# A change to a kernel

A Trainium2 kernel in Tile for eight cores. Each change is traced through the code before it is run; then its result is given, and at the end why.

## The inputs

From the reference program:

~~~python
kernel_name = 'mk_xattn_seq_d1_seqx_r2_f32fa6'
~~~

The reference program's inputs, by name, type and shape, before any split over the cores:

~~~text
x: bfloat16 [2, 2048, 640]
ctx_768: bfloat16 [2, 128, 384]
L0_xattn_Wq: bfloat16 [640, 640]
L0_xattn_Wk: bfloat16 [384, 640]
L0_xattn_Wv: bfloat16 [384, 640]
L0_xattn_Wq_ca: bfloat16 [4, 640]
L0_xattn_Wk_ca: bfloat16 [384, 640]
L0_xattn_Wv_ca: bfloat16 [384, 640]
L0_xattn_Wout: bfloat16 [640, 640]
L0_xattn_b_out: bfloat16 [640]
~~~

## The kernel

This version passes the check below. Lines that stand in the diff are not repeated here, as marked.

~~~python
import ml_dtypes
import numpy as np
import concourse.bass as bass
import concourse.tile as tile
from concourse import mybir
from concourse.libnrt import (
    PhysicalAddress,
    get_dma_mask_from_physical,
    logical_to_physical_core_id,
)
BF = mybir.dt.bfloat16
F32 = mybir.dt.float32
ALU = mybir.AluOpType
ACTF = mybir.ActivationFunctionType
AX = mybir.AxisListType
GROUPS = [list(range(8))]
HEADS = 8
DH = 80
TOK = 512
# ... lines 20 to 25 stand in the diff
    return {
        "x": ("core_a", ("core_b", "hbm"), None),
        "ctx_768": ("core_a", None, None),
    }
def _tables():
    p = np.arange(128)
    ident = np.eye(128, dtype=np.float32)
    ch = 128 * np.arange(5)[None, :] + p[:, None]
# ... lines 34 to 49 stand in the diff
        j = r % 4
        for n in range(TOK):
            q = idx[512 * j + n] - WIN[j]
            if n < 256:
                e[r, q, 0, n] = 1
            elif q < 49:
                e[r, q, 1, n - 256] = 1
# ... lines 57 to 63 stand in the diff
    Wq, Wk, Wv = ins["L0_xattn_Wq"], ins["L0_xattn_Wk"], ins["L0_xattn_Wv"]
# ... lines 65 to 76 stand in the diff
        tc.psum_pool(name="big", bufs=2) as bigp,
        tc.psum_pool(name="mm", bufs=4) as mmp,
    ):
# ... lines 80 to 90 stand in the diff
        wo_sb = wp.tile([128, 5, 640], BF, name="wo_sb")
        wk_sb = wp.tile([128, 3, 640], BF, name="wk_sb")
        wv_sb = wp.tile([128, 3, 640], BF, name="wv_sb")
# ... lines 94 to 125 stand in the diff
        def mmt(name="mm"):
# ... lines 127 to 135 stand in the diff
                        jj = (r + dj) % 4
                        dst = PhysicalAddress.from_phys(
                            logical_to_physical_core_id(lg - r + (r // 4) * 4 + jj, arm.node_id_4), node_id=arm.node_id_4)
                        full = get_dma_mask_from_physical(arm.pa.phys, dst.phys)
                        cc.remote_dma(dst_of(r % 4), src, remote_sem=sem,
                                      pid=dst.pnc, routing_id=dst.rid, dma_engine_mask=full & (0xF << (4 * dj)))
# ... lines 142 to 226 stand in the diff
                    for c in range(3):
                        nc.tensor.matmul(ps[:, 32 * d:32 * d + 32], w_sb[:, c, 128 * d:128 * (d + 1)],
# ... lines 229 to 242 stand in the diff
                    nc.tensor.matmul(ps[:, 32 * k:32 * k + 32], wqT[:, d, 128 * k:128 * (k + 1)], k2b[:, d, :],
                                     start=(d == 0), stop=(d == 4))
            for k, hs in COMB:
                n = len(hs)
                nc.vector.tensor_tensor(
                    k2w[:, COFF[k]:COFF[k] + n, :],
# ... lines 249 to 323 stand in the diff
                nc.vector.tensor_tensor(sd[:], s2v, mx2[:].unsqueeze(2).to_broadcast([nq, 8, 4]), ALU.subtract)
                pe = wp.tile([nq, 8, 4], F32, name=f"pe{p}")
                nc.scalar.activation(pe[:], sd[:], ACTF.Exp, scale=SC)
                l2 = wp.tile([nq, 8], F32, name=f"l2{p}")
# ... lines 328 to 413 stand in the diff
                        dst = PhysicalAddress.from_phys(logical_to_physical_core_id(lg - r, arm.node_id_4), node_id=arm.node_id_4)
                        mask = get_dma_mask_from_physical(arm.pa.phys, dst.phys)
                        for t in tt:
                            cc.remote_dma(allo[:, t, r, :], osb[:, t, :], remote_sem=cc.sems[t],
                                          pid=dst.pnc, routing_id=dst.rid, dma_engine_mask=mask)
                    else:
                        total = sum(bin(get_dma_mask_from_physical(
# ... lines 421 to 448 stand in the diff
~~~

## The check

Each version is built for the chip and then run in the instruction-level simulator with its race detector on. The run must end, and the outputs must be finite and agree with the reference within bounds. A version can fail by a data race, a semaphore race, a deadlock, NaN or inf, wrong values, a read of memory that it has not written, or a refusal by the build. The simulator fills memory that was never written with NaN and refuses most reads of bytes that still belong to an earlier tile. Tile gives a tile its slot at its first write; tiles of one tag take their slots in the order in which the code first writes them, while other ready work may be reordered; a deadlock over slots is found when the kernel is built.

## Change 1, to the kernel above

~~~diff
--- before.py
+++ after.py
@@ -20,6 +20,7 @@
 SC = float(DH) ** -0.5
 WIN = [0, 95, 191, 287]
 NQS = [49, 48]
+BOUND = 15.0
 COMB = [(0, [0, 1]), (1, [1, 2, 3]), (2, [3, 4]), (3, [4, 5, 6]), (4, [6, 7])]
 COFF = [0, 2, 5, 7, 10]
 def input_shard_spec():
@@ -34,16 +35,18 @@
     m40 = (ch[:, :, None] // DH == np.arange(8)[None, None, :]).astype(np.float32)
     m32 = np.repeat(m40, 4, axis=2)
     hm = np.stack([m40[:, k, h] for k, hs in COMB for h in hs], axis=1)
-    hmask = ((p[:, None] % 32) // 4 == np.arange(8)[None, :]).astype(np.float32)
+    row = p % 32
+    head = np.where((row >= 1) & (row < 17), 4 * ((p // 32) % 2) + (row - 1) // 4, -1)
+    hmask = (head[:, None] == np.arange(8)[None, :]).astype(np.float32)
     sel = np.zeros((128, 128), np.float32)
     for c in range(128):
-        sel[c % 4, c] = 1
-    onesw = np.zeros((128, 128), np.float32)
-    onesw[::32] = 1
-    cst = np.concatenate([m32.reshape(128, 160), hmask, sel, onesw], axis=1)
-    selh = np.zeros((128, 8, 124), np.float32)
-    for h in range(8):
-        selh[h, h, :] = 1
+        if head[c] >= 0:
+            sel[(c % 32 - 1) % 4, c] = 1
+    sel32 = np.zeros((128, 32), np.float32)
+    for c in range(32):
+        sel32[c % 4, c] = 1
+    cst = np.concatenate([m32.reshape(128, 160), hmask, sel, sel32, np.ones((128, 1))], axis=1)
+    sc = np.concatenate([hm, (row == 0)[:, None]], axis=1).astype(np.float32)
     idx = np.linspace(0, 383, 2048).astype(np.int64)
     e = np.zeros((8, 49, 3, 256), np.float32)
     for r in range(8):
@@ -57,7 +60,7 @@
             else:
                 e[r, q - 49, 2, n - 256] = 1
     b = ml_dtypes.bfloat16
-    return ident.astype(b), cst.astype(b), hm.astype(np.float32), selh.reshape(128, 992).astype(b), e.reshape(8, 49, 768).astype(b)
+    return ident.astype(b), cst.astype(b), sc, e.reshape(8, 49, 768).astype(b)
 def kernel(tc, ins, outs):
     nc = tc.nc
     x, ctx = ins["x"], ins["ctx_768"]
@@ -65,12 +68,13 @@
     Wqca, Wkca, Wvca = ins["L0_xattn_Wq_ca"], ins["L0_xattn_Wk_ca"], ins["L0_xattn_Wv_ca"]
     Wo, bo = ins["L0_xattn_Wout"], ins["L0_xattn_b_out"]
     out = outs[0]
-    id_t, cst_t, sc_t, selh_t, e_t = _tables()
+    id_t, cst_t, sc_t, e_t = _tables()
     id_d = nc.inline_tensor(id_t, name="id_tab")
     cst_d = nc.inline_tensor(cst_t, name="cst_tab")
     sc_d = nc.inline_tensor(sc_t, name="sc_tab")
-    selh_d = nc.inline_tensor(selh_t, name="selh_tab")
     e_d = nc.inline_tensor(e_t, name="e_tab")
+    PE, ACT, DVE, POOL, SP = (mybir.EngineType.PE, mybir.EngineType.Activation, mybir.EngineType.DVE,
+                              mybir.EngineType.Pool, mybir.EngineType.SP)
     with (
         tc.sbuf_pool(name="w", bufs=1) as wp,
         tc.sbuf_pool(name="rot", bufs=2) as rp,
@@ -80,11 +84,11 @@
         pid = nc.sync.partition_id()
         x_sb = wp.tile([128, 4, 640], BF, name="x_sb")
         ident = wp.tile([128, 128], BF, name="ident")
-        cst = wp.tile([128, 424], BF, name="cst")
-        sct = wp.tile([128, 12], F32, name="sct")
-        selh = wp.tile([128, 8, 124], BF, name="selh")
+        cst = wp.tile([128, 329], BF, name="cst")
+        sct = wp.tile([128, 13], F32, name="sct")
         e_sb = wp.tile([49, 768], BF, name="e_sb")
         ctx_sb = wp.tile([128, 384], BF, name="ctx_sb")
+        ca_sb = wp.tile([4, 384], BF, name="ca_sb")
         cw = wp.tile([4, 97], BF, name="cw")
         wqca_sb = wp.tile([4, 640], BF, name="wqca_sb")
         wq_sb = wp.tile([128, 5, 640], BF, name="wq_sb")
@@ -94,32 +98,38 @@
         wkca_sb = wp.tile([128, 3, 640], BF, name="wkca_sb")
         wvca_sb = wp.tile([128, 3, 640], BF, name="wvca_sb")
         bo_sb = wp.tile([128, 640], BF, name="bo_sb")
+        def rows3(w):
+            return w[:, :].rearrange("(k p) d -> p k d", p=128)
         xv = x[0].rearrange("(t p) c -> p t c", p=128)
+        j = pid % 4
         nc.sync.dma_start(out=ident[:], in_=id_d[:, :])
+        nc.scalar.dma_start(out=wqca_sb[:], in_=Wqca[:, :])
+        nc.scalar.dma_start(out=ca_sb[:], in_=ctx[0, 124:128, :])
         for t in range(4):
             nc.sync.dma_start(out=x_sb[:, t], in_=xv[:, t])
-        nc.scalar.dma_start(out=wqca_sb[:], in_=Wqca[:, :])
-        j = pid % 4
-        nc.sync.dma_start(out=cst[:], in_=cst_d[:, :])
+        nc.scalar.dma_start(out=cst[:], in_=cst_d[:, :])
+        nc.scalar.dma_start(out=sct[:], in_=sc_d[:, :])
+        nc.sync.dma_start(out=wq_sb[:], in_=rows3(Wq))
+        nc.scalar.dma_start(out=ctx_sb[:], in_=ctx[0])
+        nc.sync.dma_start(out=wkca_sb[:], in_=rows3(Wkca))
         nc.sync.dma_start(out=cw[:], in_=ctx[0, 124:128, bass.ds(j * 287 // 3, 97)])
-        nc.sync.dma_start(out=wq_sb[:], in_=Wq[:, :].rearrange("(k p) d -> p k d", p=128))
-        nc.sync.dma_start(out=ctx_sb[:], in_=ctx[0])
-        nc.sync.dma_start(out=sct[:], in_=sc_d[:, :])
-        nc.sync.dma_start(out=wkca_sb[:], in_=Wkca[:, :].rearrange("(k p) d -> p k d", p=128))
         m32 = cst[:, 0:160].rearrange("p (k r) -> p k r", r=32)
         hmask = cst[:, 160:168]
         sel = cst[0:4, 168:296]
-        onesw = cst[:, 296:424]
-        nmt = wp.tile([128, 4, 128], BF, name="nmt")
+        sel32 = cst[0:4, 296:328]
+        ones = cst[:, 328:329]
+        warm = wp.tile([128, 512], BF, name="warm")
+        wqA = wp.tile([128, 5, 64], BF, name="wqA")
         xK = wp.tile([128, 4, 8, 33], BF, name="xK")
-        vaug = wp.tile([128, 8, 81], BF, name="vaug")
-        warm = wp.tile([128, 512], BF, name="warm")
+        Vm = wp.tile([128, 12, 128], BF, name="Vm")
+        nmz = wp.tile([128, 4, 128], BF, name="nmz")
         nc.gpsimd.memset(warm[:], 0.0)
-        nc.gpsimd.memset(nmt[:], 0.0)
+        nc.gpsimd.memset(wqA[:], 0.0)
         nc.gpsimd.memset(xK[:, :, :, 32:33], 1.0)
-        nc.gpsimd.memset(vaug[:, :, 80:81], 1.0)
-        gsb = wp.tile([128, 128], BF, name="gsb")
-        allG = wp.tile([128, 4, 128], BF, name="allG")
+        nc.gpsimd.memset(Vm[:], 0.0)
+        nc.gpsimd.memset(nmz[:], 0.0)
+        gsb = wp.tile([128, 257], BF, name="gsb")
+        allG = wp.tile([128, 4, 257], BF, name="allG")
         allK = wp.tile([128, 4, 4, 264], BF, name="allK")
         allo = wp.tile([128, 4, 8, 640], BF, name="allo")
         osb = wp.tile([128, 4, 640], BF, name="osb")
@@ -127,9 +137,10 @@
             return mmp.tile([128, 512], F32, name=name, tag="mm")
         def trp(name):
             return mmp.tile([128, 1024], BF, name=name, tag="mm")
-        with tc.collective(replica_groups=GROUPS, shared_outs=[allG[:], allK[:], allo[:]], sems=6) as cc:
+        with tc.collective(replica_groups=GROUPS, shared_outs=[allG[:], allK[:], allo[:]], sems=6) as cc, \
+                tc.manual_schedule(engines={PE, ACT, DVE}):
             def send4(dst_of, src, sem):
-                for arm in tc.SwitchCoreId([mybir.EngineType.Pool], n=128):
+                for arm in tc.SwitchCoreId([POOL], n=128):
                     lg = arm.logical
                     r = lg % 8
                     for dj in range(4):
@@ -142,85 +153,62 @@
             ps = mmt("warmps")
             for i in range(7):
                 nc.tensor.matmul(ps[:], warm[:, 0:128], warm[:], start=True, stop=True)
-            wqA = wp.tile([128, 5, 32], BF, name="wqA")
-            ps = mmt("wps")
-            for k in range(5):
-                nc.tensor.matmul(ps[:, 32 * k:32 * k + 32], wqca_sb[:, 128 * k:128 * (k + 1)], sel[:, 0:32], start=True, stop=True)
-            nc.vector.tensor_tensor(wqA[:], ps[:, 0:160].rearrange("p (k r) -> p k r", r=32), m32, ALU.mult)
             xT = wp.tile([128, 5, TOK], BF, name="xT")
-            gps = mmt("gps")
-            for t in range(4):
-                ts = slice(128 * t, 128 * (t + 1))
+            def x_transpose(t):
                 ps = trp("xT_ps")
                 for k in range(5):
                     nc.tensor.transpose(ps[:, 128 * k:128 * (k + 1)], x_sb[:, t, 128 * k:128 * (k + 1)], ident[:])
-                nc.vector.tensor_copy(xT[:, :, ts], ps[:, 0:640].rearrange("p (k n) -> p k n", n=128))
+                dst, src = xT[:, :, 128 * t:128 * (t + 1)], ps[:, 0:640].rearrange("p (k n) -> p k n", n=128)
+                if t % 2 == 0:
+                    nc.vector.tensor_copy(dst, src)
+                else:
+                    nc.scalar.copy(dst, src)
+            x_transpose(0)
+            x_transpose(1)
+            x_transpose(2)
+            ps = mmt("wps")
+            for k in range(5):
+                nc.tensor.matmul(ps[:, 32 * k:32 * k + 32], wqca_sb[:, 128 * k:128 * (k + 1)], sel32, start=True, stop=True)
+            nc.vector.tensor_tensor(
+                wqA[:].rearrange("p k (y r) -> p k y r", y=2)[:, :, :, 1:17],
+                ps[:, 0:160].rearrange("p (k y r) -> p k y r", k=5, y=2),
+                m32.rearrange("p k (y r) -> p k y r", y=2), ALU.mult)
+            x_transpose(3)
+            cps = mmt("cps")
+            nc.tensor.matmul(cps[:, 0:384], sel, ca_sb[:, :], start=True, stop=True)
+            cmax = wp.tile([128, 1], F32, name="cmax")
+            nc.vector.tensor_reduce(cmax[:], cps[:, 0:384], axis=AX.X, op=ALU.max, apply_absolute_value=True)
+            gps = mmt("gps")
             for k in range(5):
                 for t in range(4):
-                    nc.tensor.matmul(gps[32 * t:32 * t + 32, 0:128], wqA[:, k, :], xT[:, k, 128 * t:128 * (t + 1)],
-                                     start=(k == 0), stop=(k == 4), skip_group_check=True)
-            nc.vector.tensor_copy(gsb[:], gps[:, 0:128])
-            cps = mmt("cps")
+                    y = t % 2
+                    nc.tensor.matmul(gps[64 * y:64 * y + 64, 128 * (t // 2):128 * (t // 2) + 128], wqA[:, k, :],
+                                     xT[:, k, 128 * t:128 * (t + 1)], start=(k == 0 and t < 2), stop=(k == 4),
+                                     skip_group_check=True)
+            gmax = wp.tile([128, 1], F32, name="gmax")
+            nc.scalar.activation(gsb[:, 0:256], gps[:, 0:256], ACTF.Identity, bias=sct[:, 12:13])
+            nc.vector.tensor_reduce(gmax[:], gps[:, 0:256], axis=AX.X, op=ALU.max, apply_absolute_value=True)
+            nc.vector.tensor_scalar(gsb[:, 256:257], gmax[:], cmax[:], BOUND / SC, ALU.mult, ALU.is_gt)
+            send4(lambda s: allG[:, s, :], gsb[:], cc.sems[4])
+            cc.wait_inc(cc.sems[4], 16, acquire=[allG[:]], expected_ns=2500)
+            cps = mmt("cps2")
             nc.tensor.matmul(cps[:, 0:97], sel, cw[:, :], start=True, stop=True)
-            QB = []
-            q0 = 0
-            for p, nq in enumerate(NQS):
-                qb = wp.tile([128, 8 * nq], BF, name=f"QB{p}")
+            QB = [wp.tile([128, 8 * nq], BF, name=f"QB{p}") for p, nq in enumerate(NQS)]
+            def queries(p):
+                nq, q0 = NQS[p], 49 * p
                 nc.vector.tensor_tensor(
-                    qb[:].rearrange("p (h q) -> p h q", q=nq),
+                    QB[p][:].rearrange("p (h q) -> p h q", q=nq),
                     cps[:, q0:q0 + nq].unsqueeze(1).to_broadcast([128, 8, nq]),
                     hmask.unsqueeze(2).to_broadcast([128, 8, nq]), ALU.mult)
-                QB.append(qb)
-                q0 += nq
-            nc.vector.tensor_copy(wk_sb[0:1, 0, 0:1], QB[1][0:1, 0:1])
-            send4(lambda s: allG[:, s, :], gsb[:], cc.sems[4])
-            cc.wait_inc(cc.sems[4], 16, acquire=[allG[:]], expected_ns=2500)
-            nc.sync.dma_start(out=wk_sb[:], in_=Wk[:, :].rearrange("(k p) d -> p k d", p=128))
-            nc.sync.dma_start(out=selh[:].rearrange("p h k -> p (h k)"), in_=selh_d[:, :])
-            nc.sync.dma_start(out=wv_sb[:], in_=Wv[:, :].rearrange("(k p) d -> p k d", p=128))
-            nc.sync.dma_start(out=bo_sb[:], in_=bo[:].partition_broadcast(128))
-            nc.sync.dma_start(out=wo_sb[:], in_=Wo[:, :].rearrange("(k p) d -> p k d", p=128))
-            nc.sync.dma_start(out=wvca_sb[:], in_=Wvca[:, :].rearrange("(k p) d -> p k d", p=128))
-            nc.sync.dma_start(out=e_sb[:], in_=e_d[bass.ds(pid, 1), :, :].squeeze(0))
-            Gf = allG[:].rearrange("p s n -> p (s n)")
-            nmB = [wp.tile([128, 8 * nq], BF, name=f"nmB{p}") for p, nq in enumerate(NQS)]
-            def row_max(p):
-                qb, w = QB[p], 8 * NQS[p]
-                nmh = wp.tile([128, 3, 2], BF, name=f"nmh{p}")
-                nmm = wp.tile([128, 4], BF, name=f"nmm{p}")
-                for i in range(3):
-                    for half in range(2):
-                        ps = bigp.tile([128, 2, 512], F32, name="smax", tag="big")
-                        for tt in range(2):
-                            t = 2 * half + tt
-                            nc.tensor.matmul(ps[:, tt, :], qb[32 * t:32 * t + 32, 128 * i:128 * (i + 1)],
-                                             Gf[32 * t:32 * t + 32, :], start=True, stop=True)
-                        nc.vector.tensor_reduce(nmh[:, i, half:half + 1], ps[:].rearrange("p a b -> p (a b)"),
-                                                axis=AX.X, op=ALU.max, negate=True)
-                if w > 384:
-                    ps = mmt("smaxx")
-                    for t in range(4):
-                        nc.tensor.matmul(ps[32 * t:32 * t + 32, :], qb[32 * t:32 * t + 32, w - 32:w],
-                                         Gf[32 * t:32 * t + 32, :], start=True, stop=True)
-                    nc.vector.tensor_reduce(nmm[:, 3:4], ps[:], axis=AX.X, op=ALU.max, negate=True)
-                nc.vector.tensor_tensor(nmm[:, 0:3], nmh[:, :, 0], nmh[:, :, 1], ALU.min)
-                tps = mmt("nm_ps")
-                for i in range(4 if w > 384 else 3):
-                    nc.tensor.matmul(tps[:, 128 * i:128 * (i + 1)], nmm[:, i:i + 1].to_broadcast([128, 128]), ident[:],
-                                     start=True, stop=True)
-                nc.scalar.copy(nmB[p][:, 0:384], tps[:, 0:384])
-                if w > 384:
-                    n = w - 384
-                    nc.vector.tensor_reduce(
-                        nmB[p][:, 384:w], tps[:, 384:512].rearrange("p (t c) -> p c t", c=32)[:, 32 - n:32, :],
-                        axis=AX.X, op=ALU.min)
+            queries(0)
+            nc.vector.tensor_copy(wk_sb[0:1, 0, 0:1], QB[0][0:1, 0:1])
+            nc.sync.dma_start(out=wk_sb[:], in_=rows3(Wk))
+            nc.sync.dma_start(out=wv_sb[:], in_=rows3(Wv))
             ctxT = wp.tile([128, 3, 128], BF, name="ctxT")
-            ps = trp("ctx_ps")
-            for c in range(3):
-                nc.tensor.transpose(ps[:, 128 * c:128 * (c + 1)], ctx_sb[:, 128 * c:128 * (c + 1)], ident[:])
-            nc.scalar.copy(ctxT[:].rearrange("p c t -> p (c t)"), ps[:, 0:384])
             k2b = wp.tile([128, 5, 32], BF, name="k2b")
             v2b = wp.tile([128, 5, 32], BF, name="v2b")
+            wqT = wp.tile([128, 5, 640], BF, name="wqT")
+            k2w = wp.tile([128, 12, 32], BF, name="k2w")
             def char_proj(w_sb, dst):
                 ps = mmt("k2ps")
                 for d in range(5):
@@ -229,14 +217,40 @@
                                          ctxT[:, c, 124:128].unsqueeze(1).to_broadcast([128, 8, 4]),
                                          start=(c == 0), stop=(c == 2))
                 nc.vector.tensor_tensor(dst[:], ps[:, 0:160].rearrange("p (k r) -> p k r", r=32), m32, ALU.mult)
-            char_proj(wkca_sb, k2b)
-            wqT = wp.tile([128, 5, 640], BF, name="wqT")
-            for d in range(5):
+            def wq_transpose(d):
                 ps = trp("wqT_ps")
                 for k in range(5):
                     nc.tensor.transpose(ps[:, 128 * k:128 * (k + 1)], wq_sb[:, k, 128 * d:128 * (d + 1)], ident[:])
-                nc.scalar.copy(wqT[:, d, :], ps[:, 0:640])
-            k2w = wp.tile([128, 12, 32], BF, name="k2w")
+                if d % 2 == 0:
+                    nc.scalar.copy(wqT[:, d, :], ps[:, 0:640])
+                else:
+                    nc.vector.tensor_copy(wqT[:, d, :], ps[:, 0:640])
+            def x_char(t):
+                ps = mmt("xkps")
+                for k, hs in COMB:
+                    n = len(hs)
+                    nc.tensor.matmul(ps[:, 32 * hs[0]:32 * (hs[0] + n)], xT[:, k, 128 * t:128 * (t + 1)],
+                                     k2w[:, COFF[k]:COFF[k] + n, :].rearrange("p n r -> p (n r)"),
+                                     start=(k == 0), stop=(k == 4), skip_group_check=True)
+                dst, src = xK[:, t, :, 0:32], ps[:, 0:256].rearrange("p (h r) -> p h r", r=32)
+                if t % 2 == 0:
+                    nc.scalar.copy(dst, src)
+                else:
+                    nc.vector.tensor_copy(dst, src)
+            for d in range(2):
+                wq_transpose(d)
+            ps = trp("ctx_ps")
+            for c in range(3):
+                nc.tensor.transpose(ps[:, 128 * c:128 * (c + 1)], ctx_sb[:, 128 * c:128 * (c + 1)], ident[:])
+            nc.vector.tensor_copy(ctxT[:].rearrange("p c t -> p (c t)"), ps[:, 0:384])
+            for d in range(2, 5):
+                wq_transpose(d)
+            char_proj(wkca_sb, k2b)
+            queries(1)
+            fps = mmt("fps")
+            nc.tensor.matmul(fps[0:1, 0:4], ones, allG[:, :, 256], start=True, stop=True)
+            flag = wp.tile([1, 1], mybir.dt.int32, name="flag")
+            nc.vector.tensor_reduce(flag[:], fps[0:1, 0:4], axis=AX.X, op=ALU.max)
             ps = mmt("k2wps")
             for k in range(5):
                 for d in range(5):
@@ -249,75 +263,79 @@
                     ps[:, 32 * k:32 * k + 32].unsqueeze(1).to_broadcast([128, n, 32]),
                     sct[:, COFF[k]:COFF[k] + n].unsqueeze(2).to_broadcast([128, n, 32]), ALU.mult)
             for t in range(4):
-                ps = mmt("xkps")
-                for k, hs in COMB:
-                    n = len(hs)
-                    nc.tensor.matmul(ps[:, 32 * hs[0]:32 * (hs[0] + n)], xT[:, k, 128 * t:128 * (t + 1)],
-                                     k2w[:, COFF[k]:COFF[k] + n, :].rearrange("p n r -> p (n r)"),
-                                     start=(k == 0), stop=(k == 4), skip_group_check=True)
-                nc.scalar.copy(xK[:, t, :, 0:32], ps[:, 0:256].rearrange("p (h r) -> p h r", r=32))
-            row_max(0)
+                x_char(t)
+            nc.vector.tensor_copy(wo_sb[0:1, 0, 0:1], xK[0:1, 3, 0, 0:1])
             send4(lambda s: allK[:, s], xK[:].rearrange("p t h r -> p t (h r)"), cc.sems[5])
             cc.wait_inc(cc.sems[5], 16, acquire=[allK[:]], expected_ns=4500)
-            KT = wp.tile([128, 5, 124], BF, name="KT")
-            KTm = wp.tile([128, 12, 124], BF, name="KTm")
-            for d, hs in COMB:
-                ps = mmt("ktps")
-                for c in range(3):
-                    nc.tensor.matmul(ps[:, 0:124], wk_sb[:, c, 128 * d:128 * (d + 1)], ctxT[:, c, 0:124],
-                                     start=(c == 0), stop=(c == 2))
-                nc.scalar.copy(KT[:, d, :], ps[:, 0:124])
-                for i, h in enumerate(hs):
-                    nc.gpsimd.tensor_scalar(KTm[:, COFF[d] + i, :], KT[:, d, :], sct[:, COFF[d] + i:COFF[d] + i + 1], None, ALU.mult)
-            QT = wp.tile([128, 5, TOK], BF, name="QT")
-            for d in range(5):
-                ps = mmt("qps")
-                for k in range(5):
-                    nc.tensor.matmul(ps[:], wq_sb[:, k, 128 * d:128 * (d + 1)], xT[:, k, :], start=(k == 0), stop=(k == 4))
-                nc.scalar.copy(QT[:, d, :], ps[:])
-            for half in range(2):
-                ps = mmt("vps")
-                for c in range(3):
-                    nc.tensor.matmul(ps[0:124, 0:320], ctxT[:, c, 0:124], wv_sb[:, c, 320 * half:320 * (half + 1)],
-                                     start=(c == 0), stop=(c == 2))
-                nc.scalar.copy(vaug[0:124, 4 * half:4 * half + 4, 0:80],
-                               ps[0:124, 0:320].rearrange("p (h d) -> p h d", d=80))
-            def char_attn(p):
-                qb, nq = QB[p], NQS[p]
+            nc.sync.dma_start(out=bo_sb[:], in_=bo[:].partition_broadcast(128))
+            nc.sync.dma_start(out=wo_sb[:], in_=rows3(Wo))
+            nc.sync.dma_start(out=wvca_sb[:], in_=rows3(Wvca))
+            nc.sync.dma_start(out=e_sb[:], in_=e_d[bass.ds(pid, 1), :, :].squeeze(0))
+            def group(y, c):
+                return slice(64 * y + 32 * c, 64 * y + 32 * c + 32)
+            def row_max(p):
+                qb, w = QB[p], 8 * NQS[p]
+                tiles = [(0, 128), (128, 256), (256, 384)] + ([(w - 128, w)] if w > 384 else [])
+                nmh = wp.tile([128, 4, 4], BF, name=f"nmh{p}")
+                tps = trp("nm_ps")
+                for i, (lo, hi) in enumerate(tiles):
+                    types = [c for c in range(2) if lo < (c + 1) * w // 2 and hi > c * w // 2]
+                    for y in range(2):
+                        ps = bigp.tile([128, 2, 512], F32, name="smax", tag="big")
+                        for a in range(4):
+                            for c in types:
+                                nc.tensor.matmul(ps[:, a // 2, 256 * (a % 2):256 * (a % 2) + 256], qb[group(y, c), lo:hi],
+                                                 allG[group(y, c), a, 0:256], start=(a % 2 == 0 and c == types[0]),
+                                                 stop=(a % 2 == 1 and c == types[-1]), skip_group_check=True)
+                        nc.vector.tensor_reduce(nmh[:, i, y:y + 1], ps[:].rearrange("p a b -> p (a b)"),
+                                                axis=AX.X, op=ALU.max, negate=True)
+                    nc.vector.tensor_tensor(
+                        nmz[:, i, :].rearrange("p (g r) -> p g r", g=4)[:, :, 0:1],
+                        nmh[:, i, 0:1].unsqueeze(1).to_broadcast([128, 4, 1]),
+                        nmh[:, i, 1:2].unsqueeze(1).to_broadcast([128, 4, 1]), ALU.min)
+                    nc.tensor.transpose(tps[:, 128 * i:128 * (i + 1)], nmz[:, i, :], ident[:])
+                nc.vector.tensor_tensor(qb[:, 0:384], tps[:, 0:384], qb[:, 0:384], ALU.add)
+                if w > 384:
+                    nc.vector.tensor_tensor(qb[:, 384:w], tps[:, 512 - (w - 384):512], qb[:, 384:w], ALU.add)
+            bad = nc.values_load(flag[0:1, 0:1], engines=(PE, DVE), min_val=0, max_val=128)
+            with tc.If(bad > 0):
+                row_max(0)
+                row_max(1)
+            PT = [wp.tile([128, 16, 8 * nq], BF, name=f"PT{p}") for p, nq in enumerate(NQS)]
+            S2 = {}
+            def p_step(p, i):
+                nq = NQS[p]
                 w = 8 * nq
-                PT = wp.tile([128, 16, w], BF, name=f"PT{p}")
-                s2 = mmt(f"s2ps{p}")
-                for s in range(4):
-                    for a in range(2):
-                        ps = bigp.tile([128, 2, 512], F32, name="sT", tag="big")
-                        for tt in range(2):
-                            t = 2 * a + tt
-                            nc.tensor.matmul(ps[:, tt, 0:w], allG[32 * t:32 * t + 32, s, :], qb[32 * t:32 * t + 32, :],
-                                             start=True, stop=False)
-                        for tt in range(2):
-                            t = 2 * a + tt
-                            nc.tensor.matmul(ps[:, tt, 0:w], onesw[32 * t:32 * t + 32, :], nmB[p][32 * t:32 * t + 32, :],
-                                             start=False, stop=True)
-                        kt = 4 * s + 2 * a
-                        nc.scalar.activation(PT[:, kt:kt + 2, :], ps[:, :, 0:w], ACTF.Exp, scale=SC)
-                        for tt in range(2):
-                            for h in range(8):
-                                first = s == 0 and a == 0 and tt == 0 and h == 0
-                                last = s == 3 and a == 1 and tt == 1 and h == 7
-                                nc.tensor.matmul(s2[0:nq, 33 * h:33 * h + 33], PT[:, kt + tt, nq * h:nq * (h + 1)],
-                                                 allK[:, s, 2 * a + tt, 33 * h:33 * h + 33],
-                                                 start=first, stop=last, skip_group_check=True)
-                return s2
-            def merge(p, s2):
+                s, tp = divmod(i, 2)
+                ps = bigp.tile([128, 2, 512], F32, name="sT", tag="big")
+                for c in range(2):
+                    for y in range(2):
+                        nc.tensor.matmul(ps[:, y, c * w // 2:(c + 1) * w // 2], allG[group(y, c), s, 128 * tp:128 * tp + 128],
+                                         QB[p][group(y, c), c * w // 2:(c + 1) * w // 2],
+                                         start=(c == 0), stop=(c == 1), skip_group_check=True)
+                nc.scalar.activation(PT[p][:, 2 * i:2 * i + 2, :], ps[:, :, 0:w], ACTF.Exp, scale=SC)
+            def s2_step(p, i):
                 nq = NQS[p]
-                R = s2[0:nq, 0:264].rearrange("p (h r) -> p h r", r=33)
+                s, tp = divmod(i, 2)
+                if i == 0:
+                    S2[p] = mmt(f"s2ps{p}")
+                for y in range(2):
+                    for h in range(8):
+                        nc.tensor.matmul(S2[p][0:nq, 33 * h:33 * h + 33], PT[p][:, 2 * i + y, nq * h:nq * (h + 1)],
+                                         allK[:, s, 2 * tp + y, 33 * h:33 * h + 33],
+                                         start=(i == 0 and y == 0 and h == 0), stop=(i == 7 and y == 1 and h == 7),
+                                         skip_group_check=True)
+            P2 = {}
+            def merge(p):
+                nq = NQS[p]
+                R = S2[p][0:nq, 0:264].rearrange("p (h r) -> p h r", r=33)
                 rl = wp.tile([nq, 8], F32, name=f"rl{p}")
                 nc.vector.reciprocal(rl[:], R[:, :, 32])
                 Rn = wp.tile([nq, 8, 32], F32, name=f"Rn{p}")
                 nc.vector.tensor_tensor(Rn[:], R[:, :, 0:32], rl[:].unsqueeze(2).to_broadcast([nq, 8, 32]), ALU.mult)
-                S2 = wp.tile([nq, 32], F32, name=f"S2{p}")
-                nc.vector.tensor_reduce(S2[:], Rn[:].rearrange("p h r -> p r h"), axis=AX.X, op=ALU.add)
-                s2v = S2[:].rearrange("p (h t) -> p h t", t=4)
+                s2 = wp.tile([nq, 32], F32, name=f"S2{p}")
+                nc.vector.tensor_reduce(s2[:], Rn[:].rearrange("p h r -> p r h"), axis=AX.X, op=ALU.add)
+                s2v = s2[:].rearrange("p (h t) -> p h t", t=4)
                 mx2 = wp.tile([nq, 8], F32, name=f"mx2{p}")
                 nc.vector.tensor_reduce(mx2[:], s2v, axis=AX.X, op=ALU.max)
                 sd = wp.tile([nq, 8, 4], F32, name=f"sd{p}")
@@ -328,86 +346,113 @@
                 nc.vector.tensor_reduce(l2[:], pe[:], axis=AX.X, op=ALU.add)
                 rl2 = wp.tile([nq, 8], F32, name=f"rl2{p}")
                 nc.vector.reciprocal(rl2[:], l2[:])
-                P2 = wp.tile([nq, 4, 32], BF, name=f"P2{p}")
-                nc.vector.tensor_tensor(P2[:].rearrange("p g (h t) -> p g h t", t=4),
+                P2[p] = wp.tile([nq, 4, 32], BF, name=f"P2{p}")
+                nc.vector.tensor_tensor(P2[p][:].rearrange("p g (h t) -> p g h t", t=4),
                                         pe[:].unsqueeze(1).to_broadcast([nq, 4, 8, 4]),
                                         rl2[:].unsqueeze(1).unsqueeze(3).to_broadcast([nq, 4, 8, 4]), ALU.mult)
-                return P2[:].rearrange("p g r -> p (g r)")
-            nmT = wp.tile([128, TOK], BF, name="nmT")
-            PM = wp.tile([128, 8, TOK], BF, name="PM")
-            hsT = wp.tile([128, 4, 640], BF, name="hsT")
-            def main_half(p):
-                hs2 = slice(256 * p, 256 * (p + 1))
-                tps = trp("nmt_ps")
-                for t in (2 * p, 2 * p + 1):
-                    ts = slice(128 * t, 128 * (t + 1))
-                    for half in range(2):
-                        ps = mmt("sps")
-                        todo = [(k, [h for h in hs if h // 4 == half]) for k, hs in COMB]
-                        todo = [(k, hs) for k, hs in todo if hs]
-                        for i, (k, hs) in enumerate(todo):
-                            o = COFF[k] + COMB[k][1].index(hs[0])
-                            n = len(hs)
-                            c0 = 124 * (hs[0] - 4 * half)
-                            nc.tensor.matmul(ps[:, c0:c0 + 124 * n], QT[:, k, ts],
-                                             KTm[:, o:o + n, :].rearrange("p n k -> p (n k)"),
-                                             start=(i == 0), stop=(i == len(todo) - 1), skip_group_check=True)
-                        nc.vector.tensor_reduce(nmt[:, t, 4 * half:4 * half + 4],
-                                                ps[:, 0:496].rearrange("p (h k) -> p h k", k=124),
-                                                axis=AX.X, op=ALU.max, negate=True)
-                    nc.tensor.transpose(tps[:, ts], nmt[:, t, :], ident[:])
-                nc.vector.tensor_copy(nmT[:, hs2], tps[:, hs2])
-                for h0 in range(0, 8, 2):
-                    ps = mmt("stps")
-                    n = 0
-                    for h in (h0, h0 + 1):
-                        po = ps[0:124, 256 * (h - h0):256 * (h - h0) + 256]
-                        for k, o in [(k, COFF[k] + hs.index(h)) for k, hs in COMB if h in hs]:
-                            nc.tensor.matmul(po, KTm[:, o, :], QT[:, k, hs2], start=(n == 0), stop=False, skip_group_check=True)
-                            n += 1
-                        nc.tensor.matmul(po, selh[:, h, :], nmT[:, hs2], start=False, stop=(h > h0), skip_group_check=True)
-                    nc.scalar.activation(PM[0:124, h0:h0 + 2, hs2], ps[0:124, :].rearrange("p (h n) -> p h n", n=256),
-                                         ACTF.Exp, scale=SC)
-                for t in (2 * p, 2 * p + 1):
-                    ts = slice(128 * t, 128 * (t + 1))
-                    hs_t = rp.tile([128, 8, 80], BF, name="hs_t", tag="hs")
-                    rc = rp.tile([128, 8], F32, name="rc", tag="rc")
-                    for half in range(2):
-                        ps = mmt("avps")
-                        for hh in range(4):
-                            h = 4 * half + hh
-                            nc.tensor.matmul(ps[:, 81 * hh:81 * hh + 81], PM[0:124, h, ts], vaug[0:124, h, :], start=True, stop=True)
-                        pv = ps[:, 0:324].rearrange("p (h d) -> p h d", d=81)
-                        nc.vector.reciprocal(rc[:, 4 * half:4 * half + 4], pv[:, :, 80])
-                        nc.vector.tensor_tensor(hs_t[:, 4 * half:4 * half + 4, :], pv[:, :, 0:80],
-                                                rc[:, 4 * half:4 * half + 4].unsqueeze(2).to_broadcast([128, 4, 80]), ALU.mult)
-                    hflat = hs_t[:].rearrange("p h d -> p (h d)")
-                    hps = trp("hsT_ps")
-                    for k in range(5):
-                        nc.tensor.transpose(hps[:, 128 * k:128 * (k + 1)], hflat[:, 128 * k:128 * (k + 1)], ident[:])
-                    nc.vector.tensor_copy(hsT[:, t, :], hps[:, 0:640])
+            P2x = wp.tile([128, TOK], BF, name="P2x")
+            def expand(p):
+                terms = [(0, 0)] if p == 0 else [(0, 1), (1, 2)]
+                ps = mmt("p2ps")
+                for i, (pp, c) in enumerate(terms):
+                    nq = NQS[pp]
+                    nc.tensor.matmul(ps[:, 0:256], P2[pp][:].rearrange("p g r -> p (g r)"), e_sb[0:nq, 256 * c:256 * c + 256],
+                                     start=(i == 0), stop=(i == len(terms) - 1))
+                nc.scalar.copy(P2x[:, 256 * p:256 * (p + 1)], ps[:, 0:256])
+            KTm = wp.tile([128, 12, 124], BF, name="KTm")
+            QT = wp.tile([128, 5, TOK], BF, name="QT")
+            vsb = wp.tile([128, 640], BF, name="vsb")
+            PMt = wp.tile([128, 4, 8, 128], BF, name="PMt")
+            hsT = wp.tile([128, 5, TOK], BF, name="hsT")
+            vs = wp.tile([128, 640], BF, name="vs")
+            def k_proj(d):
+                hs = COMB[d][1]
+                n = len(hs)
+                ps = mmt("ktps")
+                for c in range(3):
+                    nc.tensor.matmul(ps[:, 0:124], wk_sb[:, c, 128 * d:128 * (d + 1)], ctxT[:, c, 0:124],
+                                     start=(c == 0), stop=(c == 2))
+                nc.vector.tensor_tensor(
+                    KTm[:, COFF[d]:COFF[d] + n, :], ps[:, 0:124].unsqueeze(1).to_broadcast([128, n, 124]),
+                    sct[:, COFF[d]:COFF[d] + n].unsqueeze(2).to_broadcast([128, n, 124]), ALU.mult)
+            def q_proj(d):
+                ps = mmt("qps")
+                for k in range(5):
+                    nc.tensor.matmul(ps[:], wq_sb[:, k, 128 * d:128 * (d + 1)], xT[:, k, :], start=(k == 0), stop=(k == 4))
+                nc.vector.tensor_scalar(QT[:, d, :], ps[:], SC, None, ALU.mult)
+            def v_proj(half):
+                ps = mmt("vps")
+                for c in range(3):
+                    nc.tensor.matmul(ps[0:124, 0:320], ctxT[:, c, 0:124], wv_sb[:, c, 320 * half:320 * (half + 1)],
+                                     start=(c == 0), stop=(c == 2))
+                nc.vector.tensor_copy(vsb[0:124, 320 * half:320 * (half + 1)], ps[0:124, 0:320])
+            def v_place():
+                for k, hs in COMB:
+                    for i, h in enumerate(hs):
+                        lo, hi = max(80 * h, 128 * k), min(80 * h + 80, 128 * k + 128)
+                        nc.gpsimd.tensor_copy(Vm[0:124, COFF[k] + i, lo - 128 * k:hi - 128 * k], vsb[0:124, lo:hi])
+            PS = {}
+            def scores(t):
+                ts = slice(128 * t, 128 * (t + 1))
+                nb = rp.tile([128, 8], F32, name="nb", tag="nb")
+                l = rp.tile([128, 8], F32, name="l", tag="l")
+                rc = rp.tile([128, 8], F32, name="rc", tag="rc")
+                pm = PS[t] = rp.tile([128, 8, 124], BF, name="pm", tag="pm")
+                for half in range(2):
+                    ps = mmt("sps")
+                    todo = [(k, [h for h in hs if h // 4 == half]) for k, hs in COMB]
+                    todo = [(k, hs) for k, hs in todo if hs]
+                    for i, (k, hs) in enumerate(todo):
+                        o = COFF[k] + COMB[k][1].index(hs[0])
+                        n = len(hs)
+                        c0 = 124 * (hs[0] - 4 * half)
+                        nc.tensor.matmul(ps[:, c0:c0 + 124 * n], QT[:, k, ts],
+                                         KTm[:, o:o + n, :].rearrange("p n k -> p (n k)"),
+                                         start=(i == 0), stop=(i == len(todo) - 1), skip_group_check=True)
+                    nc.vector.tensor_reduce(nb[:, 4 * half:4 * half + 4], ps[:, 0:496].rearrange("p (h k) -> p h k", k=124),
+                                            axis=AX.X, op=ALU.max, negate=True)
+                    for hh in range(4):
+                        h = 4 * half + hh
+                        nc.scalar.activation(pm[:, h, :], ps[:, 124 * hh:124 * hh + 124], ACTF.Exp, bias=nb[:, h:h + 1],
+                                             accum_out=l[:, h:h + 1])
+                nc.vector.reciprocal(rc[:], l[:])
+                nc.vector.tensor_tensor(pm[:], pm[:], rc[:].unsqueeze(2).to_broadcast([128, 8, 124]), ALU.mult)
+            def p_transpose(t):
+                ps = trp("pmT_ps")
+                for h in range(8):
+                    nc.tensor.transpose(ps[0:124, 128 * h:128 * (h + 1)], PS[t][:, h, :], ident[:])
+                nc.vector.tensor_copy(PMt[0:124, t].rearrange("p h n -> p (h n)"), ps[0:124, :])
+            def heads_out(p):
+                for ks in ((0, 1), (2, 3), (4,)):
+                    ps = mmt("avps")
+                    for i, k in enumerate(ks):
+                        hs = COMB[k][1]
+                        for n, h in enumerate(hs):
+                            nc.tensor.matmul(ps[:, 256 * i:256 * i + 256], Vm[0:124, COFF[k] + n, :],
+                                             PMt[0:124, 2 * p:2 * p + 2, h, :], start=(i == 0 and n == 0),
+                                             stop=(i == len(ks) - 1 and n == len(hs) - 1), skip_group_check=True)
+                    nc.scalar.copy(hsT[:, ks[0]:ks[0] + len(ks), 256 * p:256 * p + 256],
+                                   ps[:, 0:256 * len(ks)].rearrange("p (k n) -> p k n", n=256))
             xb = wp.tile([128, 4, 640], F32, name="xb")
-            for t in range(4):
+            def residual(t):
                 nc.gpsimd.tensor_tensor(xb[:, t, :], x_sb[:, t, :], bo_sb[:], ALU.add)
-            P2x = wp.tile([128, TOK], BF, name="P2x")
-            vs = wp.tile([128, 640], BF, name="vs")
-            def final(p, expand):
-                ps = mmt("p2ps")
-                for i, (lhsT, e) in enumerate(expand):
-                    nc.tensor.matmul(ps[:, 0:256], lhsT, e, start=(i == 0), stop=(i == len(expand) - 1))
-                nc.scalar.copy(P2x[:, 256 * p:256 * (p + 1)], ps[:, 0:256])
-                for t in (2 * p, 2 * p + 1):
-                    for half in range(2):
-                        cs = slice(320 * half, 320 * (half + 1))
-                        ps = mmt("ops")
-                        for k in range(5):
-                            nc.tensor.matmul(ps[:, 0:320], hsT[:, t, 128 * k:128 * (k + 1)], wo_sb[:, k, cs], start=(k == 0), stop=False)
-                        nc.tensor.matmul(ps[:, 0:320], P2x[:, 128 * t:128 * (t + 1)], vs[:, cs], start=False, stop=True)
-                        nc.vector.tensor_tensor(osb[:, t, cs], ps[:, 0:320], xb[:, t, cs], ALU.add)
+            def v_char(half):
+                ps = mmt("vsps")
+                for k in (0, 4, 1, 2, 3):
+                    g = k % 4
+                    nc.tensor.matmul(ps[32 * g:32 * g + 32, 0:320], v2b[:, k, :], wo_sb[:, k, 320 * half:320 * (half + 1)],
+                                     start=(k < 4), stop=(k != 0))
+                nc.scalar.copy(vs[:, 320 * half:320 * (half + 1)], ps[:, 0:320])
+            def project(t, half):
+                ts, cs = slice(128 * t, 128 * (t + 1)), slice(320 * half, 320 * (half + 1))
+                ps = mmt("ops")
+                for k in range(5):
+                    nc.tensor.matmul(ps[:, 0:320], hsT[:, k, ts], wo_sb[:, k, cs], start=(k == 0), stop=False)
+                nc.tensor.matmul(ps[:, 0:320], P2x[:, ts], vs[:, cs], start=False, stop=True)
+                nc.vector.tensor_tensor(osb[:, t, cs], ps[:, 0:320], xb[:, t, cs], ALU.add)
             ov = out.rearrange("b (j t p) c -> p t (b j) c", t=4, p=128)
-            def gather(p):
-                tt = (2 * p, 2 * p + 1)
-                for arm in tc.SwitchCoreId([mybir.EngineType.Pool], n=128):
+            def gather(tt):
+                for arm in tc.SwitchCoreId([POOL], n=128):
                     lg = arm.logical
                     r = lg % 8
                     if r != 0:
@@ -421,28 +466,72 @@
                             logical_to_physical_core_id(lg + s, arm.node_id_4), arm.pa.phys)).count("1") for s in range(1, 8))
                         for t in tt:
                             cc.wait_inc(cc.sems[t], total, acquire=[allo[:, t]])
-                for arm in tc.SwitchCoreId([mybir.EngineType.SP], n=128):
+                for arm in tc.SwitchCoreId([SP], n=128):
                     if arm.logical % 8 == 0:
                         for t in tt:
                             nc.sync.dma_start(out=ov[:, t, 0, :], in_=osb[:, t, :])
                             nc.sync.dma_start(out=ov[:, t, 1:8, :], in_=allo[:, t, 1:8, :])
+            p_step(0, 0)
+            p_step(0, 1)
+            for d in range(5):
+                k_proj(d)
+            p_step(0, 2)
+            q_proj(0)
+            p_step(0, 3)
+            q_proj(1)
+            p_step(0, 4)
+            q_proj(2)
+            p_step(0, 5)
+            q_proj(3)
+            p_step(0, 6)
+            q_proj(4)
+            p_step(0, 7)
+            v_proj(0)
+            v_proj(1)
+            v_place()
+            for t in range(4):
+                residual(t)
+            scores(0)
+            for i in range(4):
+                s2_step(0, i)
+            scores(1)
+            for i in range(4, 8):
+                s2_step(0, i)
+            merge(0)
+            p_step(1, 0)
+            p_step(1, 1)
+            p_transpose(0)
+            p_step(1, 2)
+            p_transpose(1)
+            p_step(1, 3)
+            heads_out(0)
             char_proj(wvca_sb, v2b)
-            s2a = char_attn(0)
-            main_half(0)
-            row_max(1)
-            s2b = char_attn(1)
-            main_half(1)
-            for half in range(2):
-                ps = mmt("vsps")
-                for k in (0, 4, 1, 2, 3):
-                    g = k % 4
-                    nc.tensor.matmul(ps[32 * g:32 * g + 32, 0:320], v2b[:, k, :], wo_sb[:, k, 320 * half:320 * (half + 1)],
-                                     start=(k < 4), stop=(k != 0))
-                nc.scalar.copy(vs[:, 320 * half:320 * (half + 1)], ps[:, 0:320])
-            with tc.high_priority(600):
-                P2a = merge(0, s2a)
-                final(0, [(P2a, e_sb[0:49, 0:256])])
-            gather(0)
-            P2b = merge(1, s2b)
-            final(1, [(P2a, e_sb[0:49, 256:512]), (P2b, e_sb[0:48, 512:768])])
-            gather(1)
+            v_char(0)
+            v_char(1)
+            expand(0)
+            p_step(1, 4)
+            project(0, 0)
+            project(0, 1)
+            p_step(1, 5)
+            project(1, 0)
+            project(1, 1)
+            p_step(1, 6)
+            gather((0, 1))
+            scores(2)
+            p_step(1, 7)
+            for i in range(4):
+                s2_step(1, i)
+            scores(3)
+            for i in range(4, 8):
+                s2_step(1, i)
+            p_transpose(2)
+            merge(1)
+            p_transpose(3)
+            heads_out(1)
+            expand(1)
+            project(2, 0)
+            project(2, 1)
+            gather((2,))
+            project(3, 0)
+            project(3, 1)
+            gather((3,))
~~~

### Trace

1. Hunks, in the diff's order.
- Tables: `hmask`, `sel` rebuilt; `sel32`, a ones column and `BOUND` added; `cst` is 329 wide, `sct` 13, `selh` gone.
- Loads: `ca_sb` added, queues reordered. `wqA` [128,5,64], `Vm` and `nmz` are zeroed; `gsb` and `allG` have 257 columns.
- `manual_schedule` for PE, ACT, DVE; projections to G repacked as 64-row blocks; a flag column in `gsb`.
- Row maximum moved under `tc.If(bad > 0)`; `nmB` is replaced by row 0 of each 32-row group of `QB`.
- `p_step` and `s2_step` replace `char_attn`; two groups of one `y` write one bank of `big`.
- Main attention: `scores`, `p_transpose`, `heads_out`; tags `nb`, `l`, `rc`, `pm`, two slots each.
- The tail is interleaved; `gather` is called for t 0 and 1, then 2, then 3.

2. Table widths: 160+8+128+32+1 = 329, and the slices 160:168, 168:296, 296:328 and 328:329 cover them. `hm` has 12 columns, and `(row == 0)` makes 13. Closed.

3. Do the rows agree? Partition 64y+32c+row has head 4c+(row-1)//4 and char (row-1)%4 for row 1 to 16. `wqA` column 32c+1+r takes m32 column 16c+r, head 4c+r//4, and its weights come through `sel32`, char r%4. Both sides agree. Columns 0 and 17 to 31 stay at the memset's zero.

4. G bank: at k=0, t=0 starts rows 0-63, cols 0:128; t=1 starts rows 64-127; t=2 writes rows 0-63, cols 128:256 with start false. The start of t=0 cleared the whole bank on quadrants 0 and 1, so t=2 overwrites. At k=2 everything accumulates; at k=4 it ends. All have K=128, so one row tile. Then `Identity` with bias `sct[:, 12:13]` puts 1 in row 0 of each group. ACT and DVE both read `gps`, but same-bank accesses of two engines in one tensor are serialized by Tile.

5. Flag: `gmax*cmax > BOUND/SC` gives 0 or 1; `ones` sums at most 128 rows, inside `max_val=128`. Unflagged rows bound each term at 15 after scaling, and four chars give at most 60, so Exp stays finite in fp32 and bf16. Column 256 is written before `send4`, and `wait_inc` acquires `allG` before the reads.

6. Can the fixed order deadlock over `mm`'s four slots? `cps2` lives from its matmul to `queries(1)`, across the `wqT_ps`, `ctx_ps` and `k2ps` tiles, each released by its reader earlier in program order. One held slot leaves three from the free pool. The passing code held `s2a` across `main_half(0)` in code order, so slots likely do not rotate blindly. `S2[0]` lives across `scores(1)` only, `S2[1]` across `scores(3)` and `p_transpose(2)`. `pm` has t=0 and t=1 transposed before `scores(2)`. `big` tiles are each released by their Exp in `p_step` and by their `tensor_reduce` in `row_max`. PSUM is 2×2+4 = 8 banks. No cycle.

7. Bias under the `If`: `nmz` writes row 0 of each group, the transpose puts the negated maximum in partitions 0, 32, 64, 96, and `qb` gets it there, where it was zero. For w=392, `tps[:, 504:512]` serves the last 8 columns. If the branch is skipped, `QB` is already fully written. DVE and PE alone appear inside, and both load `bad`.

8. `p_step(0, 0)`: w=392, `ps` has two banks. The matmuls in order are:
- c=0,y=0: partitions 0-31, bank 0, cols 0:196, start;
- c=0,y=1: partitions 64-95, bank 1, cols 0:196, start;
- c=1,y=0: partitions 32-63, bank 0, cols 196:392;
- c=1,y=1: partitions 96-127, bank 1, cols 196:392.
The values are right: the third finds cleared bits and overwrites. `PT` index 2i+y equals 4s+2tp+y, the `allK` tile. p_step(0, 7) is s=3, tp=1; p_step(1, i) has w=384 and halves of 192.

9. Are two of these in one bank at once? `ps[:, y, c * w // 2:(c + 1) * w // 2]` with `group(y, c)` as K rows makes the first matmul row tile 0 and the third row tile 32, both writing all 128 partitions of bank 0. The Trainium skill's TensorE page says matmuls in different row groups run concurrently, starting about 4 ns apart; 196 columns take at least 80 ns warm. So the third begins while the first still streams. In-order completion does not separate them.

10. Does something order them? Both are on TensorE, in one tile. The skill's PSUM page says software must keep different row tiles out of one bank at the same time, and that two such writes into one bank × quadrant raise PSUM_COLLISION, disjoint columns of four or more included. Tile gives two TensorE instructions only queue order, which is stated as insufficient across row tiles. `manual_schedule` fixes order, not completion. Nothing between the matmuls waits. In the old code bank `tt` took only `32 * t:32 * t + 32` in both the G and the `onesw` matmul, so one row tile per bank; `smaxx` used four row tiles in four different quadrants. The new form lacks both protections. `row_max` does the same in middle tiles (128:256 uses c=0 and c=1), but only when flagged.

11. Remaining places. `s2_step`, `scores`, `q_proj`, `k_proj`, `v_char` contract over the full height, starting at partition 0: one row tile. `scores` gives negated max as bias, `accum_out` sums, and `rc` normalises. `p_transpose` writes 8×128 bf16 columns, one 2 KiB bank. `heads_out`: the first start clears the bank, and the second k overwrites its own 256 columns and then accumulates. `Vm` is zero outside each head's slice, placed by GpSimd from SBUF `vsb`. `hsT` [128,5,512] matches `project`.

12. Collectives: `gather` uses `cc.sems[t]` once per t, and sems 4 and 5 each serve one exchange. The one-element copies into `wk_sb` and `wo_sb` precede whole DMA loads, which are tracked. No second increment meets a wait.

13. Weighing: values, flags, slots and semaphores close. What remains is the cross-row-tile write of one PSUM bank in every `p_step`, unconditional and with no order but the queue. Whether the race detector models row-tile concurrency is not shown by the lines, which leaves real room for a pass. The forecast is a PSUM bank conflict, first in `p_step(0, 0)`.

Verdict before the run: it fails with a data race (chance of passing: 45 in 100).

### Result

The version failed with a data race.

~~~text
concourse.bass_interp.WorkerRaceCondition: Worker process crashed during simulation: 1 (exit code 1), 2 (exit code 1), 3 (exit code 1), 4 (exit code 1), 6 (exit code 1)
Worker 1 raised bass_rust.PsumBankConflict: PSUM bank conflict (core 0): PE WRITE(sT_1540) and the earlier PE WRITE(sT_1540) both use PSUM bank 0, partitions 0-31, and nothing orders them: the earlier instruction is PE instruction #288 and engine PE is only synchronized with PE instructions through #286. PSUM collision: two Tensor Engine matmuls from different row tiles (stationary operands at SBUF partitions 0 and 32, tiling mode 32x128) write the same PSUM bank quadrant (partitions 0-127 and 0-127) without ordering. The PE array runs different row tiles of one tiling mode concurrently; on tr [cut]
Prior Instruction I-1541 :  PE Matmult wait:S[PE_88]>=217 out=[dt.float32@sT_1540_set:[[1024, 128], [1, 196]]] in=[dt.bfloat16@QB0_746_set:[[392, 32], [1, 196]], dt.bfloat16@allG_148_set:[[1028, 32], [1, 128]]] start_tensor_calc=True stop_tensor_calc=False tile_size=(32, 128) tile_position=(0, 0) ldweights=False  layer=timed_kernel
Current Instruction I-1543 :  PE Matmult out=[dt.float32@sT_1540_set+196:[[1024, 128], [1, 196]]] in=[dt.bfloat16@QB0_746_set+12740:[[392, 32], [1, 196]], dt.bfloat16@allG_148_set+32896:[[1028, 32], [1, 128]]] start_tensor_calc=False stop_tensor_calc=True tile_size=(32, 128) tile_position=(32, 0) ldweights=False  layer=timed_kernel
Prior Instruction Traceback:
File "kernel.py", line 474, in kernel
p_step(0, 0)
File "kernel.py", line 313, in p_step
nc.tensor.matmul(ps[:, y, c * w // 2:(c + 1) * w // 2], allG[group(y, c), s, 128 * tp:128 * tp + 128],
~~~

## Trying a fix

Steps 9 and 10 found it: I-1541 and I-1543 are the y=0 matmuls of `p_step(0, 0)`, stationary at partitions 0 and 32, both writing `sT_1540`, bank 0. PE #288 is synchronized only through #286. One 64-row contraction per `y` cures this and `row_max`; the bias then needs one row.

~~~diff
--- before.py
+++ after.py
@@ -272,6 +272,6 @@
             nc.sync.dma_start(out=wvca_sb[:], in_=rows3(Wvca))
             nc.sync.dma_start(out=e_sb[:], in_=e_d[bass.ds(pid, 1), :, :].squeeze(0))
-            def group(y, c):
-                return slice(64 * y + 32 * c, 64 * y + 32 * c + 32)
+            def group(y):
+                return slice(64 * y, 64 * y + 64)
             def row_max(p):
                 qb, w = QB[p], 8 * NQS[p]
@@ -280,18 +280,16 @@
                 tps = trp("nm_ps")
                 for i, (lo, hi) in enumerate(tiles):
-                    types = [c for c in range(2) if lo < (c + 1) * w // 2 and hi > c * w // 2]
                     for y in range(2):
                         ps = bigp.tile([128, 2, 512], F32, name="smax", tag="big")
                         for a in range(4):
-                            for c in types:
-                                nc.tensor.matmul(ps[:, a // 2, 256 * (a % 2):256 * (a % 2) + 256], qb[group(y, c), lo:hi],
-                                                 allG[group(y, c), a, 0:256], start=(a % 2 == 0 and c == types[0]),
-                                                 stop=(a % 2 == 1 and c == types[-1]), skip_group_check=True)
+                            nc.tensor.matmul(ps[:, a // 2, 256 * (a % 2):256 * (a % 2) + 256], qb[group(y), lo:hi],
+                                             allG[group(y), a, 0:256], start=(a % 2 == 0),
+                                             stop=(a % 2 == 1), skip_group_check=True)
                         nc.vector.tensor_reduce(nmh[:, i, y:y + 1], ps[:].rearrange("p a b -> p (a b)"),
                                                 axis=AX.X, op=ALU.max, negate=True)
                     nc.vector.tensor_tensor(
-                        nmz[:, i, :].rearrange("p (g r) -> p g r", g=4)[:, :, 0:1],
-                        nmh[:, i, 0:1].unsqueeze(1).to_broadcast([128, 4, 1]),
-                        nmh[:, i, 1:2].unsqueeze(1).to_broadcast([128, 4, 1]), ALU.min)
+                        nmz[:, i, :].rearrange("p (g r) -> p g r", g=2)[:, :, 0:1],
+                        nmh[:, i, 0:1].unsqueeze(1).to_broadcast([128, 2, 1]),
+                        nmh[:, i, 1:2].unsqueeze(1).to_broadcast([128, 2, 1]), ALU.min)
                     nc.tensor.transpose(tps[:, 128 * i:128 * (i + 1)], nmz[:, i, :], ident[:])
                 nc.vector.tensor_tensor(qb[:, 0:384], tps[:, 0:384], qb[:, 0:384], ALU.add)
@@ -309,9 +307,7 @@
                 s, tp = divmod(i, 2)
                 ps = bigp.tile([128, 2, 512], F32, name="sT", tag="big")
-                for c in range(2):
-                    for y in range(2):
-                        nc.tensor.matmul(ps[:, y, c * w // 2:(c + 1) * w // 2], allG[group(y, c), s, 128 * tp:128 * tp + 128],
-                                         QB[p][group(y, c), c * w // 2:(c + 1) * w // 2],
-                                         start=(c == 0), stop=(c == 1), skip_group_check=True)
+                for y in range(2):
+                    nc.tensor.matmul(ps[:, y, 0:w], allG[group(y), s, 128 * tp:128 * tp + 128], QB[p][group(y), :],
+                                     start=True, stop=True)
                 nc.scalar.activation(PT[p][:, 2 * i:2 * i + 2, :], ps[:, :, 0:w], ACTF.Exp, scale=SC)
             def s2_step(p, i):
~~~

In `p_step`, bank 0 is now written only from rows 0-63 and bank 1 only from rows 64-127. `hmask` zeroes the other heads' rows, so the longer sum adds zeros. The maximum goes only to rows 0 and 64, so it is counted once. Space and semaphores are unchanged. The first conflict stopped the run early, so a fault in the later exchange or tail could still show; the printed lines give none. Chance of passing: 84 in 100.

The patched version passed the check.

The run confirms the cure in `p_step`: each bank of `ps` has one row tile, of 64 rows. In the failing run's message PE #288 is the earlier instruction, and it is engine PE that is synchronized only through #286. The patched version was not run on a chip. The failing run's message came from `p_step`, not from the earlier `row_max`, so that core skipped the `If`. The `row_max` and `nmz` hunks were thus likely not run and rest on the code. The patch gives up the four 32-row tiles for two. The printed lines show no other place to mend.

## Why change 1 failed

The deciding rule is in the Trainium skill's PSUM page: different row tiles may not write one bank × quadrant at the same time, and software has to synchronise them. Tile adds nothing beyond queue order there.

Before the change, in `p_step`'s forerunner each bank `tt` of a tile had one row tile, since `t = 2 * a + tt` fixed both the bank and the 32 operand rows.

A chip would be harmed: the same page reports, as measured for such writes, error 1004 at four or more fp32 columns per matmul.

The trace in hindsight. Steps 8 to 10 decided it, and the message confirms their pair.

Step 10 credits the PSUM page with more than it states in "disjoint columns of four or more included". The page states disjoint columns for pairs of different engines. For two row tiles it gives one bank × quadrant and four or more fp32 columns per matmul. That the detector reports disjoint columns too is shown by the message, where the two writes take columns 0:196 and 196:392.

The recounted 329, 504:512, 196, 192 and 8 banks hold. The doubt in step 13, whether the detector models concurrent row tiles, is settled: it does. The `row_max` fault named in step 10 is absent from the patched version. Step 6 took it from `s2a` in the passing code, not from a rule, that a held slot does not block rotation.

To carry over. When matmuls that contract over fewer than 128 rows are repacked, list for each PSUM bank the operand start partitions of all its writers. Two different row tiles of one tiling mode in one bank × quadrant need a real wait or an explicit drain between them, separate banks or quadrants, or to be joined into one row tile, even at disjoint columns of one tile.
